# A change to a kernel

A Trainium2 kernel in raw Bass. Each change is traced through the code before it is run; then its result is given, and at the end why.

## The inputs

From the reference program:

~~~python
kernel_name = 'mk_adaln_d1_jaxref_r8_02c83b'
~~~

The reference program's inputs, by name, type and shape:

~~~text
L0_attn_x: float32 [2, 512, 512]
L0_attn_wq: float32 [512, 4096]
L0_attn_wk: float32 [512, 1024]
L0_attn_wv: float32 [512, 1024]
L0_attn_wo: float32 [4096, 512]
L0_ffn_w12: float32 [1024, 512]
L0_ffn_b12: float32 [1024]
L0_ffn_w3: float32 [512, 512]
L0_ffn_b3: float32 [512]
L0_c: float32 [2, 512]
L0_wmod: float32 [512, 3072]
~~~

## The kernel

This version passes the check below. Parts that the changes do not touch are left out, as marked.

~~~python
import concourse.bass as bass
from concourse import mybir
from contextlib import ExitStack
import numpy as np
B, T, HID = 2, 512, 512
H, KV, HD = 32, 8, 128
FF = 512
P = 128
TT = T // P
KC = HID // P
REP = H // KV
STEPS = B * REP
# ... lines 13 to 18 left out
ROWS = sum(ROW_W)
# ... lines 20 to 22 left out
def adaln_block(nc, x, wq, wk, wv, wo, w12, b12, w3, b3, c, wmod, cos_t, sin_t, mask_t, ident_t, out):
    f32, f32r, i32 = mybir.dt.float32, mybir.dt.float32r, mybir.dt.int32
    ALU, ACT = mybir.AluOpType, mybir.ActivationFunctionType
    x_tiles = x.rearrange("b (i p) f -> p (b i) f", p=P)
# ... lines 27 to 32 left out
    w12_v = w12.rearrange("(m p) k -> p m k", p=P)
    w3_v = w3.rearrange("(n p) m -> p n m", p=P)
    st = ExitStack()
    with st:
        def sb(name, shape, dt=f32):
            return st.enter_context(nc.sbuf_tensor(name, shape, dt))
        def sem(name):
            return st.enter_context(nc.semaphore(name))
        cos_sb = sb("cos_sb", [P, T])
        sin_sb = sb("sin_sb", [P, T])
        mask_sb = sb("mask_sb", [P, T])
        ident = sb("ident", [P, P])
        acc = sb("acc", [P, B * TT, HID])
        wq_raw = sb("wq_raw", [P, KC, REP * HD])
        wk_raw = sb("wk_raw", [P, KC, HD])
        wv_raw = sb("wv_raw", [P, KC, HD])
        wo_raw = sb("wo_raw", [P, REP, HID])
# ... lines 50 to 62 left out
        probs = sb("probs", [P, 2, ROWS])
        q_tmp = sb("q_tmp", [P, 2, 2, T])
        k_tmp = sb("k_tmp", [P, 2, T])
        vT = sb("vT", [P, T])
# ... lines 67 to 69 left out
        mod = sb("mod", [P, 6 * KC, B])
        one_plus = sb("one_plus", [P, 2 * KC, B])
        gate_sign = sb("gate_sign", [P, 2 * KC, B])
        gate = sb("gate", [P, 2 * KC, B])
        b12T = sb("b12T", [P, 2 * FF // P])
        neg_b1 = sb("neg_b1", [P, FF // P])
        stats = sb("stats", [P, B * TT, 6])
        moments = sb("moments", [P, B * TT, 2])
# ... lines 78 to 83 stand in the diff
        row_sum = sb("row_sum", [P, 2, TT])
        row_inv = sb("row_inv", [P, 2, TT])
        def bank(name):
            return st.enter_context(nc.psum_tensor(name, [P, 512], f32))
        s_row1, s_row20, s_row3 = bank("s_row1"), bank("s_row20"), bank("s_row3")
        t_col0, t_col13 = bank("t_col0"), bank("t_col13")
        q_bank, x_bank, o_bank = bank("q_bank"), bank("x_bank"), bank("o_bank")
# ... lines 91 to 95 left out
        tables_in, x_in, c_in, wmod_in, wmod_b_in, b_in = (
            sem("tables_in"), [sem(f"x_in{b}") for b in range(B)], sem("c_in"), sem("wmod_in"),
            sem("wmod_b_in"), sem("b_in"))
        wq_in, wk_in, wv_in, wo_in = sem("wq_in"), sem("wk_in"), sem("wv_in"), sem("wo_in")
        wq_hi, wq_lo, wk_hi, wk_lo = sem("wq_hi"), sem("wq_lo"), sem("wk_hi"), sem("wk_lo")
        wv_hi, wv_lo, wo_hi, wo_lo = sem("wv_hi"), sem("wv_lo"), sem("wo_hi"), sem("wo_lo")
# ... lines 102 to 108 stand in the diff
            sem("k_proj"), sem("k_copied"), sem("k_cos"), sem("k_sin"), sem("k_sum"), sem("k_hi"), sem("k_lo"))
        v_proj, v_copied, v_turned, v_hi, v_lo = (
            sem("v_proj"), sem("v_copied"), sem("v_turned"), sem("v_hi"), sem("v_lo"))
        q_proj, q_copied, q_cos, q_sin, q_sum, q_hi, q_lo = (
            sem("q_proj"), sem("q_copied"), sem("q_cos"), sem("q_sin"), sem("q_sum"), sem("q_hi"), sem("q_lo"))
        scores_ready, rows_maxed, negmax_ready, exp_done = (
            sem("scores_ready"), sem("rows_maxed"), sem("negmax_ready"), sem("exp_done"))
        inv_ready, probs_normed = sem("inv_ready"), sem("probs_normed")
# ... lines 117 to 129 stand in the diff
        h2T = attn
        k_flat = [k[:, :, :] for k in kT]
        v_flat = [v[:, :, :, :].rearrange("p b i d -> p b (i d)") for v in v_s]
        def x4_at(part, b, mc):
            if b == 1:
# ... lines 135 to 145 stand in the diff
                if per * g + off > 0:
                    eng.wait_ge(s, per * g + off)
            elif per + off > 0:
                eng.wait_ge(s, g * per + off)
            else:
# ... lines 151 to 160 stand in the diff
                return [w12T[s][:, u % KC, at:at + FF] for s in range(2)]
            return [w3T[s][:, u - 2 * KC, :] for s in range(2)]
        block = st.enter_context(nc.Block())
        @block.sync
        def _(sp):
            for b in range(B):
                sp.dma_start(acc[:, TT * b:TT * (b + 1), :], x_tiles[:, TT * b:TT * (b + 1), :]).then_inc(x_in[b], 16)
                if b == 0:
                    sp.dma_start(wmod_a[:, :, :], wmod_v[:, :, 0:2 * HID]).then_inc(wmod_in, 16)
            sp.dma_start(wk_raw[:, :, :], wk_v[:, :, 0:HD]).then_inc(wk_in, 16)
            sp.dma_start(wq_raw[:, :, :], wq_v[:, :, 0:REP * HD]).then_inc(wq_in, 16)
            sp.dma_start(wv_raw[:, :, :], wv_v[:, :, 0:HD]).then_inc(wv_in, 16)
# ... lines 173 to 175 left out
            sp.dma_start(wmod_a[:, :, :], wmod_v[:, :, 4 * HID:6 * HID]).then_inc(wmod_in, 16)
            sp.dma_start(wo_raw[:, :, :], wo_v[:, 0:REP, :]).then_inc(wo_in, 16)
            def next_weights(g):
                need(sp, wk_lo, 1, g, 1)
                sp.dma_start(wk_raw[:, :, :], wk_v[:, :, bass.ds((g + 1) * HD, HD)]).then_inc(wk_in, 16)
                need(sp, wq_lo, REP, g, REP)
                sp.dma_start(wq_raw[:, :, :], wq_v[:, :, bass.ds((g + 1) * (REP * HD), REP * HD)]).then_inc(wq_in, 16)
                need(sp, wv_lo, 1, g, 1)
                sp.dma_start(wv_raw[:, :, :], wv_v[:, :, bass.ds((g + 1) * HD, HD)]).then_inc(wv_in, 16)
                need(sp, wo_lo, REP, g, REP)
                sp.dma_start(wo_raw[:, :, :], wo_v[:, bass.ds((g + 1) * REP, REP), :]).then_inc(wo_in, 16)
            next_weights(0)
# ... lines 188 to 205 stand in the diff
                sp.wait_ge(y_made, w + 1)
                sp.dma_start(out_tiles[:, w, :], acc[:, w, :]).then_inc(y_stored, 16)
            sp.wait_ge(y_stored, 16 * B * TT)
        @block.tensor
        def _(pe):
            def product(dst, lhs, rhs, chunks):
                todo = [(cc, a, b) for cc in chunks for a, b in PARTS]
                for k, (cc, a, b) in enumerate(todo):
                    last = pe.matmul(dst, lhs(a, cc), rhs(b, cc), start=(k == 0), stop=(k == len(todo) - 1))
                return last
# ... lines 216 to 264 left out
            def attend(g, j):
# ... lines 266 to 269 left out
                for k, cols in enumerate(((0,), (1, 3), (2,))):
                    need(pe, pT_lo, 3 * STEPS, g, 3 * j + k + 1)
                    for jj in cols:
                        for a, bb in PARTS:
                            last = pe.matmul(o_bank[:, jj * P:T], v_s[a][:, b, jj, :],
                                             pT[bb][:, COL_AT[jj]:COL_AT[jj] + COL_W[jj]],
                                             start=(jj == 0 and (a, bb) == PARTS[0]),
                                             stop=(jj == 2 and (a, bb) == PARTS[-1]))
                last.then_inc(attn_done, 1)
            def project_out(g, b, i, dst, g_off=0):
                need(pe, attn_lo, STEPS, g, STEPS * g_off + REP * (b + 1))
# ... lines 281 to 286 stand in the diff
                for j in range(STEPS):
                    scores(g, j)
                    if not (first and j == 0):
# ... lines 290 to 295 stand in the diff
                        else:
                            need(pe, v_lo, 2, g, 1)
# ... lines 298 to 309 left out
                    if j == 3:
                        if first:
                            pe.wait_ge(mod_read, 2)
                        else:
                            free_x_after_wo(g, 0)
                        project_v(g, 1, 1)
# ... lines 316 to 326 stand in the diff
                        free_x_after_wo(g, TT)
                        project_v(g, 0, 2)
                    if not (first and j == 0):
                        attend(g, j - 1)
                    if j in (1, 2) and not first:
                        free_x_after_wo(g, -TT + 2 * (j - 1) + 1)
# ... lines 333 to 346 stand in the diff
            modulation(wmod_a, 0, KC, x_bank)
            modulation(wmod_a[:, :, HID:2 * HID], KC, KC, x_bank)
# ... lines 349 to 367 left out
            group(0, first=True)
            with pe.Fori(1, KV - 1) as g:
# ... lines 370 to 426 stand in the diff
            def link(ins):
                chain[0] += 1
                ins.then_inc(dve_chain, 1)
                dve.wait_ge(dve_chain, chain[0])
            def cosine_k(g, m_off):
                need(dve, k_copied, 2, g, m_off + 1)
                nc.vector.tensor_tensor(k_tmp[:, 0, :], k_tmp[:, 0, :], cos_sb[:, :], ALU.mult).then_inc(k_cos, 1)
            def cosine_q(g, j):
                need(dve, q_copied, STEPS, g, j + 1)
                part = q_tmp[:, j % 2, 0, :]
                nc.vector.tensor_tensor(part, part, cos_sb[:, :], ALU.mult).then_inc(q_cos, 1)
# ... lines 438 to 469 left out
            def v_low(g, b, m_off):
                need(dve, v_hi, 2, g, m_off + 1)
                nc.vector.tensor_tensor(v_flat[1][:, b, :], x_bank[:, :], v_flat[0][:, b, :].bitcast(f32),
                                        ALU.subtract).then_inc(v_lo, 1)
            def add_out(g, w, w_off, first=False, src=None):
                src = x_bank if src is None else src
                need(dve, wo_made, STEPS, g, w_off + 1)
                if first:
                    nc.vector.tensor_copy(acc[:, w, :], src[:, :]).then_inc(wo_added, 1)
                else:
                    nc.vector.tensor_tensor(acc[:, w, :], src[:, :], acc[:, w, :], ALU.add).then_inc(wo_added, 1)
            def group(g, first=False, last=False):
                for j in range(STEPS):
                    maxima(g, j)
# ... lines 484 to 489 stand in the diff
                        add_out(g, TT + 2 * (j - 1), -TT + 2 * (j - 1))
                    if j in (5, 6):
                        add_out(g, 2 * (j - 5), 2 * (j - 5), first=first)
# ... lines 493 to 496 left out
                    if first and j == 2:
                        dve.wait_ge(mod_made, 4)
                        nc.vector.tensor_copy(mod[:, 2 * KC:6 * KC, :].rearrange("p m b -> p (m b)"),
                                              x_bank[:, 4 * KC:12 * KC]).then_inc(mod_read, 1)
# ... lines 501 to 503 left out
                        for a, m in enumerate((2, 5)):
                            src = mod[:, m * KC:(m + 1) * KC, :]
# ... lines 506 to 514 left out
                    if j in (1, 2) and not first:
                        add_out(g, TT + 2 * (j - 1) + 1, -TT + 2 * (j - 1) + 1)
                    if j in (5, 6):
                        add_out(g, 2 * (j - 5) + 1, 2 * (j - 5) + 1, first=first)
                    if j == 3:
# ... lines 520 to 539 stand in the diff
            nc.vector.tensor_tensor(c_silu[:, :, :], c_silu[:, :, :], cT[:, :, :], ALU.mult).then_inc(c_ready, 1)
# ... lines 541 to 548 stand in the diff
            def modulate_x(b):
                for k in range(KC):
# ... lines 551 to 554 left out
                    nc.vector.tensor_scalar(k_tmp[:, u % 2, :], ln_banks[b][k][:, :], one_plus[:, k, b:b + 1],
                                            mod[:, k, b:b + 1], ALU.mult, ALU.add).then_inc(h_ready, 1)
# ... lines 557 to 559 left out
            nc.vector.tensor_copy(mod[:, 0:2 * KC, :].rearrange("p m b -> p (m b)"),
                                  x_bank[:, 0:4 * KC]).then_inc(mod_read, 1)
# ... lines 562 to 569 left out
            group(0, first=True)
            with dve.Fori(1, KV - 1) as g:
# ... lines 572 to 649 stand in the diff
            def split_hi(dst, src, done):
                nc.scalar.activation(dst, src, ACT.Copy).then_inc(done, 1)
            def wq_high(g, h, g_off):
                need(act, wq_in, 16, g, 16 * (g_off + 1))
                need(act, q_proj, STEPS, g, STEPS * g_off - REP + h + 1)
                split_hi(wq_s[0][:, h, :, :], wq_raw[:, :, h * HD:(h + 1) * HD], wq_hi)
# ... lines 656 to 682 left out
            half = HD // 2
# ... lines 684 to 707 left out
            def v_high(g, b, m_off):
                need(act, attn_done, STEPS, g, REP * (m_off - 1))
                need(act, v_turned, 2, g, m_off + 1)
                split_hi(v_flat[0][:, b, :], x_bank[:, :], v_hi)
            def attn_high(g, j):
                need(act, attn_done, STEPS, g, j + 1)
# ... lines 714 to 719 stand in the diff
                        probs_high(g, j - 1)
                    exponents(g, j)
                    if not (last and j + 2 >= STEPS):
                        q_copy(g, j + 2)
                    if j == 1:
# ... lines 725 to 730 stand in the diff
                        k_copy(g, 2)
                    if j == 3:
                        v_copy(g, 1)
                    if j == 7 and not last:
                        v_copy(g, 2)
                    if not (first and j == 0):
# ... lines 737 to 742 stand in the diff
                        v_high(g, 0, 2)
                    if j == 1 and not last:
# ... lines 745 to 754 stand in the diff
            for dst, src in ((ident, ident_t), (cos_sb, cos_t), (sin_sb, sin_t), (mask_sb, mask_t)):
                act.dma_start(dst[:, :], src).then_inc(tables_in, 16)
            act.dma_start(b12T[:, :], b12.rearrange("(m p) -> p m", p=P), allow_slow_non_contiguous=True).then_inc(b_in, 16)
            act.wait_ge(c_in, 32)
            nc.scalar.activation(c_exp[:, :, :], cT[:, :, :], ACT.Exp, scale=-1.0).then_inc(c_exped, 1)
# ... lines 760 to 780 left out
            group(0, first=True)
            with act.Fori(1, KV - 1) as g:
# ... lines 783 to 818 stand in the diff
                nc.gpsimd.tensor_tensor(dst, src, hi.bitcast(f32), ALU.subtract).then_inc(done, 1)
            def wq_low(g, h, g_off):
                need(pool, wq_hi, REP, g, REP * g_off + h + 1)
                split_lo(wq_s[1][:, h, :, :], wq_raw[:, :, h * HD:(h + 1) * HD], wq_s[0][:, h, :, :], wq_lo)
# ... lines 823 to 851 left out
            def group(g, first=False, last=False):
                for j in range(STEPS):
# ... lines 854 to 860 left out
                        k_turn(g, 1)
                    if j == 4 and not last:
# ... lines 863 to 877 stand in the diff
                    wq_low(0, 0, 0)
                b, k = u // KC, u % KC
# ... lines 880 to 890 left out
            q_low(0, 1)
            group(0, first=True)
# ... lines 893 to 907 stand in the diff
    wavelen = 2.0 * np.pi / inv
    smooth = (orig_max / wavelen - lo_ff) / (hi_ff - lo_ff)
# ... lines 910 to 938 left out
~~~

## The check

Each version is built for the chip and then run in the instruction-level simulator with its race detector on. The run must end, and the outputs must be finite and agree with the reference within bounds. A version can fail by a data race, a semaphore race, a deadlock, NaN or inf, wrong values, a read of memory that it has not written, or a refusal by the build. The simulator fills memory that was never written with NaN and refuses most reads of bytes that still belong to an earlier tile.

## Change 1, to the kernel above

~~~diff
--- before.py
+++ after.py
@@ -78,6 +78,7 @@
         rstd = sb("rstd", [P, B * TT, 1])
         var_eps = sb("var_eps", [P, B * TT, 1])
         newton = sb("newton", [P, B * TT, 1])
+        shift = sb("shift", [P, B * TT, 1])
         wait_mark = sb("wait_mark", [P, 2, 3])
         row_max = sb("row_max", [P, 2, TT])
         neg_max = sb("neg_max", [P, 2, TT])
@@ -102,7 +103,7 @@
         dve_chain = sem("dve_chain")
         c_exped, c_ready, mod_made, mod_read, mod_ready = (
             sem("c_exped"), sem("c_ready"), sem("mod_made"), sem("mod_read"), sem("mod_ready"))
-        moments_ready = sem("moments_ready")
+        stats_made, moments_ready, norm_ready = sem("stats_made"), sem("moments_ready"), sem("norm_ready")
         x_normed, x_turned, h_ready, h_hi, h_lo = (
             sem("x_normed"), sem("x_turned"), sem("h_ready"), sem("h_hi"), sem("h_lo"))
         k_proj, k_copied, k_cos, k_sin, k_sum, k_hi, k_lo = (
@@ -117,13 +118,16 @@
         pT_turned, pT_hi, pT_lo = sem("pT_turned"), sem("pT_hi"), sem("pT_lo")
         attn_done, attn_hi, attn_lo = sem("attn_done"), sem("attn_hi"), sem("attn_lo")
         wo_made, wo_added = sem("wo_made"), sem("wo_added")
-        w12_in, w3_in, f_turned, f_hi, f_lo = sem("w12_in"), sem("w3_in"), sem("f_turned"), sem("f_hi"), sem("f_lo")
+        w12_in, w3_in = [sem(f"w12_in{i}") for i in range(2)], sem("w3_in")
+        f_turned, f_hi, f_lo = sem("f_turned"), sem("f_hi"), sem("f_lo")
         gate_wide, gate_turned, gate_copied = sem("gate_wide"), sem("gate_turned"), sem("gate_copied")
         xr_in = [sem(f"xr_in{i}") for i in range(2)]
-        x_used, x1_normed, h2_turned, h2_ready, h2_hi, h2_lo = (
-            sem("x_used"), sem("x1_normed"), sem("h2_turned"), sem("h2_ready"), sem("h2_hi"), sem("h2_lo"))
-        b3_in, up_made, e_made, u_made, x4_made, x4_hi, x4_lo = (
-            sem("b3_in"), sem("up_made"), sem("e_made"), sem("u_made"), sem("x4_made"), sem("x4_hi"), sem("x4_lo"))
+        x_gated, x1_made, x1_normed, h2_turned, h2_ready, h2_hi, h2_lo = (
+            sem("x_gated"), sem("x1_made"), sem("x1_normed"), sem("h2_turned"), sem("h2_ready"), sem("h2_hi"),
+            sem("h2_lo"))
+        b3_in, gate_b3, x1_b3, up_made, e_made, x4_made, x4_hi, x4_lo = (
+            sem("b3_in"), sem("gate_b3"), sem("x1_b3"), sem("up_made"), sem("e_made"), sem("x4_made"), sem("x4_hi"),
+            sem("x4_lo"))
         down_made, y_made, y_stored = sem("down_made"), sem("y_made"), sem("y_stored")
         w12T = hT
         w3T = [w[:, :, :, :].rearrange("p r k d -> p r (k d)") for w in wq_s]
@@ -135,11 +139,11 @@
                 return wo_s[part][:, mc, :]
             return (k_flat, v_flat)[mc // 2][part][:, mc % 2, :]
         xn2 = q_tmp[:, :, :, :].rearrange("p s c t -> p (s c) t")
-        h2_tmp = k_tmp
         x_ring = [wk_raw[:, :, :].rearrange("p k d -> p (k d)"), wv_raw[:, :, :].rearrange("p k d -> p (k d)")]
-        p_flat = probs[:, :, :].rearrange("p s n -> p (s n)")
-        gate_w = [[p_flat[:, (2 * a + b) * HID:(2 * a + b + 1) * HID] for b in range(B)] for a in range(2)]
-        b3_w = p_flat[:, 4 * HID:5 * HID]
+        h2_tmp = [probs[:, 0, i * T:(i + 1) * T] for i in range(2)]
+        gate_w = [[k_tmp[:, 0, :], k_tmp[:, 1, :]], [cos_sb[:, :], sin_sb[:, :]]]
+        b3_w = vT[:, :]
+        gate_b3_w = [mask_sb[:, :], vT[:, :]]
         PARTS = [(0, 0), (0, 1), (1, 0)]
         def need(eng, s, per, g, off):
             if isinstance(g, int):
@@ -151,10 +155,13 @@
                 assert per * (KV - 2) + off <= 0
         def head(j):
             return j // STEPS, j % STEPS // REP, j % REP
-        h2_banks = [t_col13, q_bank, x_bank, o_bank]
-        up_banks = [s_row1, s_row20, s_row3, t_col0]
-        up_raw = [wq_raw[:, :, :], wo_raw[:, :, :]]
-        up_tmp = [(up_raw[s][:, 0, :], up_raw[s][:, 1, :]) for s in range(2)]
+        ln2_banks = [[s_row20, s_row3, q_bank, x_bank], [t_col0, t_col13, s_row1, o_bank]]
+        up_banks = [(s_row20, s_row3), (q_bank, x_bank)]
+        out_banks = [t_col0, t_col13, s_row1, o_bank]
+        up_tmp = [(wo_raw[:, 2 * i, :], wo_raw[:, 2 * i + 1, :]) for i in range(2)]
+        y_tmp = [wq_raw[:, i, :] for i in range(TT)]
+        f_banks = [q_bank] * 3 + [x_bank, q_bank] * 4 + [x_bank]
+        f_before = [max([v for v in range(u) if f_banks[v] is f_banks[u]], default=None) for u in range(3 * KC)]
         def f_place(u):
             if u < 2 * KC:
                 at = (u // KC) * FF
@@ -188,18 +195,19 @@
             with sp.Fori(1, KV - 1) as g:
                 next_weights(g)
             sp.wait_ge(wq_lo, REP * KV)
-            sp.dma_start(wq_raw[:, :, :], w12_v[:, 0:4, :]).then_inc(w12_in, 16)
+            sp.dma_start(wq_raw[:, :, :], w12_v[:, 0:4, :]).then_inc(w12_in[0], 16)
+            sp.wait_ge(wk_lo, KV)
+            sp.dma_start(x_ring[0], x_tiles[:, 0, :]).then_inc(xr_in[0], 16)
+            sp.wait_ge(wv_lo, KV)
+            sp.dma_start(x_ring[1], x_tiles[:, 1, :]).then_inc(xr_in[1], 16)
             sp.wait_ge(wo_lo, REP * KV)
-            sp.dma_start(wo_raw[:, :, :], w12_v[:, 4:8, :]).then_inc(w12_in, 16)
-            for w in range(B * TT):
-                if w == 0:
-                    sp.wait_ge(wk_lo, KV)
-                if w == 1:
-                    sp.wait_ge(wv_lo, KV)
-                if w >= 2:
-                    sp.wait_ge(x_used, w - 1)
+            sp.dma_start(wo_raw[:, :, :], w12_v[:, 4:8, :]).then_inc(w12_in[1], 16)
+            sp.wait_ge(v_turned, 2 * KV)
+            sp.dma_start(b3_w, b3.rearrange("(a n) -> a n", a=1).to_broadcast([P, HID])).then_inc(b3_in, 16)
+            for w in range(2, B * TT):
+                sp.wait_ge(x1_made, w - 1)
                 sp.dma_start(x_ring[w % 2], x_tiles[:, w, :]).then_inc(xr_in[w % 2], 16)
-                if w == 1:
+                if w == 3:
                     sp.wait_ge(f_turned, KC)
                     sp.dma_start(wq_raw[:, :, :], w3_v).then_inc(w3_in, 16)
             for w in range(B * TT):
@@ -281,6 +289,20 @@
                 need(pe, wo_lo, REP, g, REP * (g_off + 1))
                 product(dst, lambda a, h: attn[a][:, REP * b + h, i * P:(i + 1) * P],
                         lambda a, h: wo_s[a][:, h, :], range(REP)).then_inc(wo_made, 1)
+            def turn_gate(n, bank, src):
+                pe.wait_ge(gate_wide, n + 1)
+                for k in range(KC):
+                    last = pe.transpose(bank[:, k * P:(k + 1) * P], src[:, k * P:(k + 1) * P], ident[:, :])
+                last.then_inc(gate_turned, 1)
+            def turn_f(u):
+                if f_before[u] is not None:
+                    pe.wait_ge(f_lo, f_before[u] + 1)
+                src, rows = ((wq_raw, u), (wo_raw, u - KC), (wq_raw, u - 2 * KC))[u // KC]
+                if u % KC == 0:
+                    pe.wait_ge((*w12_in, w3_in)[u // KC], 16)
+                for i in range(4):
+                    last = pe.transpose(f_banks[u][:, i * P:(i + 1) * P], src[:, i, rows * P:(rows + 1) * P], ident[:, :])
+                last.then_inc(f_turned, 1)
             def free_x_after_wo(g, w_off):
                 need(pe, wo_added, STEPS, g, w_off)
             def group(g, first=False, last=False):
@@ -290,6 +312,13 @@
                         turn_probs(g, j - 1)
                     if not (last and j + 2 >= STEPS):
                         project_q(g, j + 2)
+                    if last and j == 6:
+                        need(pe, q_copied, STEPS, g, STEPS)
+                        turn_f(0)
+                    if last and j == 7:
+                        turn_f(2)
+                        free_x_after_wo(g, TT)
+                        turn_f(3)
                     if j == 0:
                         if first:
                             need(pe, v_lo, 2, g, 1)
@@ -316,11 +345,14 @@
                     if j == 4 and not last:
                         need(pe, v_lo, 2, g, 2)
                         project_k(g, 0, 2)
+                    if j == 4 and last:
+                        need(pe, v_lo, 2, g, 2)
+                        turn_gate(0, x_bank, gate_w[0][0])
                     if j in (5, 6):
                         if j == 5 and not last:
                             need(pe, k_copied, 2, g, 3)
                         if j == 5 and last:
-                            need(pe, v_lo, 2, g, 2)
+                            pe.wait_ge(gate_copied, 2)
                         free_x_after_wo(g, 2 * (j - 5))
                         project_out(g, 0, 2 * (j - 5), x_bank[:, :])
                     if j == 7 and not last:
@@ -333,14 +365,16 @@
                         project_out(g, 1, 2 * (j - 1) + 1, x_bank[:, :], g_off=-1)
                     if j == 3:
                         turn_v(g, 1)
+                    if j == 4 and last:
+                        pe.wait_ge(gate_copied, 1)
+                        turn_gate(1, x_bank, gate_w[0][1])
                     if j in (5, 6):
                         free_x_after_wo(g, 2 * (j - 5) + 1)
                         project_out(g, 0, 2 * (j - 5) + 1, x_bank[:, :])
                     if j == 7 and not last:
                         turn_v(g, 2)
-                    if j == 7 and last:
-                        free_x_after_wo(g, TT)
-                        need(pe, q_copied, STEPS, g, STEPS)
+                    if last and j >= 6:
+                        turn_f((1, 4)[j - 6])
             pe.wait_ge(tables_in, 64)
             pe.wait_ge(c_ready, 1)
             pe.wait_ge(wmod_in, 16)
@@ -370,57 +404,64 @@
                 group(g)
             group(KV - 1, last=True)
             turn_probs(KV - 1, STEPS - 1, final=True)
-            def turn_f(u, src):
-                if u >= 2:
-                    pe.wait_ge(f_lo, u - 1)
-                for i in range(4):
-                    last = pe.transpose((q_bank, x_bank)[u % 2][:, i * P:(i + 1) * P], src(i), ident[:, :])
-                last.then_inc(f_turned, 1)
-            pe.wait_ge(w12_in, 32)
-            for u in range(KC):
-                turn_f(u, lambda i: wq_raw[:, i, u * P:(u + 1) * P])
+            for b in range(B):
+                turn_gate(B + b, ln2_banks[0][b], gate_w[1][b])
+            for u in range(5, 2 * KC):
+                turn_f(u)
             attend(KV - 1, STEPS - 1)
-            for u in range(KC):
-                turn_f(KC + u, lambda i: wo_raw[:, i, u * P:(u + 1) * P])
-            pe.wait_ge(pT_lo, 3 * STEPS * KV)
-            out_banks = [s_row1, s_row20, s_row3, t_col0]
+            def turn_x1(b):
+                pe.wait_ge(x1_normed, TT * (b + 1))
+                for k in range(KC):
+                    for i in range(TT):
+                        last = pe.transpose(ln2_banks[b][k][:, i * P:(i + 1) * P], xn2[:, i, k * P:(k + 1) * P], ident[:, :])
+                    last.then_inc(h2_turned, 1)
+            turn_f(2 * KC)
+            turn_f(2 * KC + 1)
             for i in range(TT):
                 project_out(KV - 1, 1, i, out_banks[i][:, :])
-            pe.wait_ge(w3_in, 16)
-            for u in range(4):
-                turn_f(2 * KC + u, lambda i: wq_raw[:, i, u * P:(u + 1) * P])
-            for a in range(2):
-                for b in range(B):
-                    pe.wait_ge(gate_wide, B * a + b + 1)
-                    if B * a + b >= 1:
-                        pe.wait_ge(gate_copied, B * a + b)
-                    for k in range(KC):
-                        last = pe.transpose(o_bank[:, k * P:(k + 1) * P], xn2[:, k, 0:P], ident[:, :])
-                    last.then_inc(gate_turned, 1)
-            pe.wait_ge(f_lo, 3 * KC)
-            pe.wait_ge(gate_copied, 2 * B)
-            for b in range(B):
-                pe.wait_ge(x1_normed, TT * (b + 1))
-                if b == 1:
-                    pe.wait_ge(y_made, TT)
-                for k in range(KC):
+                if i == 0:
+                    turn_f(2 * KC + 2)
+                    turn_f(2 * KC + 3)
+                if i == 2:
+                    pe.wait_ge(f_lo, 3 * KC)
+                    pe.wait_ge(gate_copied, 2 * B)
+                    turn_x1(0)
+            def up(b, m):
+                u = TT * b + m
+                if u >= 2:
+                    pe.wait_ge(x4_made, u - 1)
+                for half in range(2):
+                    col = half * FF + m * P
+                    todo = [(k, a, bb) for k in range(KC) for a, bb in PARTS]
+                    for n, (k, a, bb) in enumerate(todo):
+                        if m == 0 and half == 0 and (a, bb) == PARTS[0]:
+                            pe.wait_ge(h2_lo, KC * b + k + 1)
+                        last = pe.matmul(up_banks[u % 2][half][:, :], w12T[a][:, k, col:col + P],
+                                         h2T[bb][:, REP * b + k, :], start=(n == 0), stop=(n == len(todo) - 1))
+                    last.then_inc(up_made, 1)
+            def down(b):
+                for ms in (range(FF // P - 1), [FF // P - 1]):
+                    pe.wait_ge(x4_lo, KC * b + ms[-1] + 1)
                     for i in range(TT):
-                        last = pe.transpose(h2_banks[k][:, i * P:(i + 1) * P], xn2[:, i, k * P:(k + 1) * P], ident[:, :])
-                    last.then_inc(h2_turned, 1)
-                pe.wait_ge(h2_lo, KC * (b + 1))
-                if b == 0:
+                        for m in ms:
+                            for a, bb in PARTS:
+                                last = pe.matmul(out_banks[i][:, :], x4_at(a, b, m)[:, i * P:(i + 1) * P], w3T[bb][:, m, :],
+                                                 start=(m == 0 and (a, bb) == PARTS[0]),
+                                                 stop=(m == FF // P - 1 and (a, bb) == PARTS[-1]))
+                        if len(ms) == 1:
+                            last.then_inc(down_made, 1)
+            for m in range(FF // P):
+                up(0, m)
+                if m == 2:
                     pe.wait_ge(wo_added, STEPS * KV)
-                for m in range(FF // P):
-                    if TT * b + m >= 2:
-                        pe.wait_ge(x4_made, TT * b + m - 1)
-                    for half in range(2):
-                        col = half * FF + m * P
-                        product(up_banks[2 * (m % 2) + half][:, :], lambda a, k: w12T[a][:, k, col:col + P],
-                                lambda a, k: h2T[a][:, REP * b + k, :], range(KC)).then_inc(up_made, 1)
-                pe.wait_ge(x4_lo, KC * (b + 1))
-                for i in range(TT):
-                    product(h2_banks[i][:, :], lambda a, m: x4_at(a, b, m)[:, i * P:(i + 1) * P],
-                            lambda a, m: w3T[a][:, m, :], range(FF // P)).then_inc(down_made, 1)
+                    turn_x1(1)
+            up(1, 0)
+            pe.wait_ge(h2_ready, B * KC)
+            down(0)
+            for m in range(1, FF // P):
+                up(1, m)
+            pe.wait_ge(y_made, TT)
+            down(1)
         @block.vector
         def _(dve):
             chain = [0]
@@ -484,6 +525,9 @@
                     if not (first and j == 0):
                         probs_low(g, j - 1)
                     normalise(g, j)
+                    if last and j >= 6:
+                        for u in ((0,), (2, 3))[j - 6]:
+                            f_low(u)
                     if not (last and j + 2 >= STEPS):
                         cosine_q(g, j + 2)
                     if j in (1, 2) and not first:
@@ -520,20 +564,47 @@
                         v_low(g, 1, 1)
                     if j == 7 and not last:
                         v_low(g, 0, 2)
-            def layer_norm_stats(w, src):
-                link(nc.vector.bn_stats(stats[:, w, :], src))
-                nc.vector.bn_aggr(moments[:, w, :], stats[:, w, :]).then_inc(moments_ready, 1)
+                    if last and j == 3:
+                        dve.wait_ge(k_lo, 2 * KV)
+                        for b in range(B):
+                            spread_gate(0, b)
+                    if last and j == 6:
+                        f_low(1)
+                        dve.wait_ge(q_sum, STEPS * KV)
+                        for b in range(B):
+                            spread_gate(1, b)
+                        for w in range(2):
+                            x1_stats(w)
+                    if last and j == 7:
+                        f_low(4)
+            def moments_of(b, done):
+                dve.wait_ge(stats_made, TT * done)
+                for w in range(TT * b, TT * (b + 1)):
+                    last = nc.vector.bn_aggr(moments[:, w, :], stats[:, w, :])
+                last.then_inc(moments_ready, 1)
+                dve.wait_ge(moments_ready, done)
             def norm_scale(b, done):
-                dve.wait_ge(moments_ready, done)
+                moments_of(b, done)
                 w = slice(TT * b, TT * (b + 1))
                 v, y, t = var_eps[:, w, :], rstd[:, w, :], newton[:, w, :]
                 link(nc.vector.tensor_scalar(v, moments[:, w, 1:2], EPS, None, ALU.add))
                 link(nc.vector.tensor_scalar(y.bitcast(i32), v.bitcast(i32), -0.5, float(0x5f3759df), ALU.mult, ALU.add))
                 for _ in range(3):
                     link(nc.vector.tensor_tensor(t, y, y, ALU.mult))
-                    link(nc.vector.tensor_tensor(t, t, v, ALU.mult))
-                    link(nc.vector.tensor_scalar(t, t, -0.5, 1.5, ALU.mult, ALU.add))
-                    link(nc.vector.tensor_tensor(y, y, t, ALU.mult))
+                    link(nc.vector.scalar_tensor_tensor(out=t, in0=t, scalar=-0.5, in1=v, op0=ALU.mult, op1=ALU.mult))
+                    link(nc.vector.scalar_tensor_tensor(out=y, in0=t, scalar=1.5, in1=y, op0=ALU.add, op1=ALU.mult))
+                nc.vector.scalar_tensor_tensor(out=shift[:, w, :], in0=moments[:, w, 0:1], scalar=-1.0, in1=y,
+                                               op0=ALU.mult, op1=ALU.mult).then_inc(norm_ready, 1)
+            def f_low(u):
+                dve.wait_ge(f_hi, u + 1)
+                dst = f_place(u)
+                nc.vector.tensor_tensor(dst[1], f_banks[u][:, :], dst[0].bitcast(f32), ALU.subtract).then_inc(f_lo, 1)
+            def spread_gate(a, b):
+                nc.vector.tensor_copy(gate_w[a][b].rearrange("p (k t) -> p k t", k=KC),
+                                      gate[:, a * KC:(a + 1) * KC, b:b + 1].to_broadcast([P, KC, P])).then_inc(gate_wide, 1)
+            def x1_stats(w):
+                dve.wait_ge(x1_made, w + 1)
+                nc.vector.bn_stats(stats[:, w, :], acc[:, w, :]).then_inc(stats_made, 1)
             dve.wait_ge(c_exped, 1)
             link(nc.vector.tensor_scalar(c_exp[:, :, :], c_exp[:, :, :], 1.0, None, ALU.add))
             link(nc.vector.reciprocal(c_silu[:, :, :], c_exp[:, :, :]))
@@ -541,8 +612,8 @@
             def norm_x(b):
                 dve.wait_ge(x_in[b], 16)
                 for w in range(TT * b, TT * (b + 1)):
-                    layer_norm_stats(w, acc[:, w, :])
-                norm_scale(b, TT * (b + 1))
+                    nc.vector.bn_stats(stats[:, w, :], acc[:, w, :]).then_inc(stats_made, 1)
+                norm_scale(b, b + 1)
                 for w in range(TT * b, TT * (b + 1)):
                     nc.vector.tensor_scalar(acc[:, w, :], acc[:, w, :], moments[:, w, 0:1], rstd[:, w, :],
                                             ALU.subtract, ALU.mult).then_inc(x_normed, 1)
@@ -572,78 +643,50 @@
                 group(g)
             group(KV - 1, last=True)
             probs_low(KV - 1, STEPS - 1)
-            def f_low(u):
-                dve.wait_ge(f_hi, u + 1)
-                dst, bnk = f_place(u), (q_bank, x_bank)[u % 2]
-                nc.vector.tensor_tensor(dst[1], bnk[:, :], dst[0].bitcast(f32), ALU.subtract).then_inc(f_lo, 1)
-            for u in range(KC):
+            for u in range(5, 2 * KC):
                 f_low(u)
             attn_low(KV - 1, STEPS - 1)
-            for u in range(KC, 2 * KC):
-                f_low(u)
-            for i, src in enumerate([s_row1, s_row20, s_row3, t_col0]):
-                add_out(KV - 1, TT + i, TT + i, src=src)
-            for u in range(2 * KC, 3 * KC):
-                f_low(u)
-            for a in range(2):
-                for b in range(B):
-                    if B * a + b >= 1:
-                        dve.wait_ge(gate_turned, B * a + b)
-                    for k in range(KC):
-                        last = nc.vector.tensor_scalar(xn2[:, k, 0:P], ident[:, :], 0.0, gate[:, a * KC + k, b:b + 1],
-                                                       ALU.mult, ALU.add)
-                    last.then_inc(gate_wide, 1)
-            dve.wait_ge(gate_copied, 2 * B)
-            dve.wait_ge(b3_in, 16)
-            def second_norm(b):
-                for w in range(TT * b, TT * (b + 1)):
-                    link(nc.vector.tensor_tensor(acc[:, w, :], acc[:, w, :], gate_w[0][b], ALU.mult))
-                    dve.wait_ge(xr_in[w % 2], 16 * (w // 2 + 1))
-                    nc.vector.tensor_tensor(acc[:, w, :], acc[:, w, :], x_ring[w % 2], ALU.add).then_inc(x_used, 1)
-                    dve.wait_ge(x_used, w + 1)
-                    layer_norm_stats(w, acc[:, w, :])
-                norm_scale(b, TT * (B + b + 1))
-                for w in range(TT * b, TT * (b + 1)):
-                    if b == 1:
-                        dve.wait_ge(h2_turned, KC)
-                    nc.vector.tensor_scalar(xn2[:, w % TT, :], acc[:, w, :], moments[:, w, 0:1], rstd[:, w, :],
-                                            ALU.subtract, ALU.mult).then_inc(x1_normed, 1)
-            def modulate_x1(b):
-                for k in range(KC):
-                    u = KC * b + k
-                    dve.wait_ge(h2_turned, u + 1)
-                    if u >= 2:
-                        dve.wait_ge(h2_lo, u - 1)
-                    nc.vector.tensor_scalar(h2_tmp[:, u % 2, :], h2_banks[k][:, :], one_plus[:, KC + k, b:b + 1],
-                                            mod[:, 3 * KC + k, b:b + 1], ALU.mult, ALU.add).then_inc(h2_ready, 1)
-            def gate_up(b):
-                for m in range(FF // P):
-                    u = TT * b + m
-                    e, r = up_tmp[u % 2]
-                    x1b, x2b = up_banks[2 * (m % 2)], up_banks[2 * (m % 2) + 1]
-                    dve.wait_ge(e_made, u + 1)
-                    link(nc.vector.tensor_scalar(e, e, 1.0, None, ALU.add))
-                    link(nc.vector.reciprocal(r, e))
-                    link(nc.vector.scalar_tensor_tensor(out=e, in0=x1b[:, :], scalar=b12T[:, m:m + 1], in1=r,
-                                                        op0=ALU.add, op1=ALU.mult))
-                    dve.wait_ge(up_made, 2 * (u + 1))
-                    nc.vector.scalar_tensor_tensor(out=r, in0=x2b[:, :], scalar=b12T[:, KC + m:KC + m + 1], in1=e,
-                                                   op0=ALU.add, op1=ALU.mult).then_inc(x4_made, 1)
+            x1_stats(2)
+            x1_stats(3)
+            f_low(2 * KC)
+            f_low(2 * KC + 1)
+            norm_scale(0, B + 1)
+            for i in range(TT):
+                add_out(KV - 1, TT + i, TT + i, src=out_banks[i])
+                if i == 0:
+                    f_low(2 * KC + 2)
+                    f_low(2 * KC + 3)
+                if i >= 1:
+                    x1_stats(TT + i - 1)
+            def gate_up(u):
+                m = u % TT
+                e, r = up_tmp[u % 2]
+                x1b, x2b = up_banks[u % 2]
+                dve.wait_ge(e_made, u + 1)
+                link(nc.vector.tensor_scalar(e, e, 1.0, None, ALU.add))
+                link(nc.vector.reciprocal(r, e))
+                link(nc.vector.scalar_tensor_tensor(out=e, in0=x1b[:, :], scalar=b12T[:, m:m + 1], in1=r,
+                                                    op0=ALU.add, op1=ALU.mult))
+                dve.wait_ge(up_made, 2 * (u + 1))
+                nc.vector.scalar_tensor_tensor(out=r, in0=x2b[:, :], scalar=b12T[:, KC + m:KC + m + 1], in1=e,
+                                               op0=ALU.add, op1=ALU.mult).then_inc(x4_made, 1)
             def finish(b):
+                if b == 1:
+                    dve.wait_ge(y_made, TT)
                 for i in range(TT):
                     w = TT * b + i
-                    tmp = up_tmp[i % 2][0]
                     dve.wait_ge(down_made, w + 1)
-                    link(nc.vector.tensor_tensor(tmp, h2_banks[i][:, :], b3_w, ALU.add))
-                    link(nc.vector.tensor_tensor(tmp, tmp, gate_w[1][b], ALU.mult))
-                    nc.vector.tensor_tensor(acc[:, w, :], acc[:, w, :], tmp, ALU.add).then_inc(y_made, 1)
-            second_norm(0)
-            modulate_x1(0)
-            second_norm(1)
+                    link(nc.vector.tensor_tensor(y_tmp[i], out_banks[i][:, :], gate_w[1][b], ALU.mult))
+                    dve.wait_ge(x1_b3, w + 1)
+                    nc.vector.tensor_tensor(acc[:, w, :], acc[:, w, :], y_tmp[i], ALU.add).then_inc(y_made, 1)
             gate_up(0)
+            x1_stats(2 * TT - 1)
+            norm_scale(1, B + 2)
+            for u in range(1, TT + 1):
+                gate_up(u)
             finish(0)
-            modulate_x1(1)
-            gate_up(1)
+            for u in range(TT + 1, 2 * TT):
+                gate_up(u)
             finish(1)
         @block.scalar
         def _(act):
@@ -714,6 +757,12 @@
                 if j >= 0:
                     need(act, wo_made, STEPS, g, TT * (j // REP - 1))
                 split_hi(attn[0][:, j % STEPS, :], o_bank[:, :], attn_hi)
+            def f_high(u):
+                act.wait_ge(f_turned, u + 1)
+                split_hi(f_place(u)[0], f_banks[u][:, :], f_hi)
+            def gate_copy(n, bank):
+                act.wait_ge(gate_turned, n + 1)
+                split_hi(gate_w[n // B][n % B], bank[:, :], gate_copied)
             def group(g, first=False, last=False):
                 for j in range(STEPS):
                     if not (first and j == 0):
@@ -725,6 +774,11 @@
                         k_high(g, 1, 1)
                     if j == 5 and not last:
                         k_high(g, 0, 2)
+                    if last and j == 4:
+                        gate_copy(0, x_bank)
+                    if last and j >= 6:
+                        for u in ((0,), (2, 3))[j - 6]:
+                            f_high(u)
                     if j == 0:
                         k_copy(g, 1)
                     if j == 4 and not last:
@@ -737,6 +791,10 @@
                         attn_high(g, j - 1)
                     if not (last and j + 2 >= STEPS):
                         q_high(g, j + 2)
+                    if last and j == 4:
+                        gate_copy(1, x_bank)
+                    if last and j >= 6:
+                        f_high((1, 4)[j - 6])
                     if j == 3:
                         v_high(g, 1, 1)
                     if j == 7 and not last:
@@ -745,10 +803,10 @@
                         wk_high(g, 1)
                     if j == 5 and not last:
                         wv_high(g, 1)
-                    if 3 <= j <= 6 and not last:
-                        wq_high(g, j - 3, 1)
-                    if j in (3, 4):
-                        for r in range(2 * (j - 3), 2 * (j - 3) + 2):
+                    if j >= 4 and not last:
+                        wq_high(g, j - 4, 1)
+                    if j == 3:
+                        for r in range(REP):
                             wo_high(g, r, first)
             act.dma_start(cT[:, :, 0], c[0, :].rearrange("(k p) -> p k", p=P), allow_slow_non_contiguous=True).then_inc(c_in, 16)
             act.dma_start(cT[:, :, 1], c[1, :].rearrange("(k p) -> p k", p=P), allow_slow_non_contiguous=True).then_inc(c_in, 16)
@@ -783,36 +841,49 @@
                 group(g)
             group(KV - 1, last=True)
             probs_high(KV - 1, STEPS - 1)
-            def f_high(u):
-                act.wait_ge(f_turned, u + 1)
-                split_hi(f_place(u)[0], (q_bank, x_bank)[u % 2][:, :], f_hi)
-            for u in range(KC):
+            for b in range(B):
+                gate_copy(B + b, ln2_banks[0][b])
+            for u in range(5, 2 * KC):
                 f_high(u)
             attn_high(KV - 1, STEPS - 1)
-            for u in range(KC, 3 * KC):
+            for u in range(2 * KC, 3 * KC):
                 f_high(u)
-            act.wait_ge(pT_turned, 3 * STEPS * KV)
-            act.dma_start(b3_w, b3.rearrange("(a n) -> a n", a=1).to_broadcast([P, HID])).then_inc(b3_in, 16)
-            for a in range(2):
-                for b in range(B):
-                    act.wait_ge(gate_turned, B * a + b + 1)
-                    split_hi(gate_w[a][b], o_bank[:, :], gate_copied)
-            for b in range(B):
+            def norm_x1(b):
+                act.wait_ge(norm_ready, B + b + 1)
+                if b == 1:
+                    act.wait_ge(h2_turned, KC)
+                for w in range(TT * b, TT * (b + 1)):
+                    nc.scalar.activation(xn2[:, w % TT, :], acc[:, w, :], ACT.Identity, bias=shift[:, w, :],
+                                         scale=rstd[:, w, :]).then_inc(x1_normed, 1)
+            def modulate_x1(b):
                 for k in range(KC):
                     u = KC * b + k
+                    act.wait_ge(h2_turned, u + 1)
+                    if u >= 2:
+                        act.wait_ge(h2_lo, u - 1)
+                    nc.scalar.activation(h2_tmp[u % 2], ln2_banks[b][k][:, :], ACT.Identity,
+                                         bias=mod[:, 3 * KC + k, b:b + 1],
+                                         scale=one_plus[:, KC + k, b:b + 1]).then_inc(h2_ready, 1)
                     act.wait_ge(h2_ready, u + 1)
-                    split_hi(h2T[0][:, REP * b + k, :], h2_tmp[:, u % 2, :], h2_hi)
-                for m in range(FF // P):
-                    u = TT * b + m
-                    act.wait_ge(up_made, 2 * u + 1)
-                    if u >= 2:
-                        act.wait_ge(x4_lo, u - 1)
-                    if b == 1 and m < 2:
-                        act.wait_ge(y_made, TT)
-                    nc.scalar.activation(up_tmp[u % 2][0], up_banks[2 * (m % 2)][:, :], ACT.Exp,
-                                         bias=neg_b1[:, m:m + 1], scale=-1.0).then_inc(e_made, 1)
-                    act.wait_ge(x4_made, u + 1)
-                    split_hi(x4_at(0, b, m), up_tmp[u % 2][1], x4_hi)
+                    split_hi(h2T[0][:, REP * b + k, :], h2_tmp[u % 2], h2_hi)
+            def up_exp(u):
+                act.wait_ge(up_made, 2 * u + 1)
+                if u >= 2:
+                    act.wait_ge(x4_lo, u - 1)
+                nc.scalar.activation(up_tmp[u % 2][0], up_banks[u % 2][0][:, :], ACT.Exp,
+                                     bias=neg_b1[:, u % TT:u % TT + 1], scale=-1.0).then_inc(e_made, 1)
+            norm_x1(0)
+            modulate_x1(0)
+            up_exp(0)
+            for u in range(B * TT):
+                if u + 1 < B * TT:
+                    up_exp(u + 1)
+                act.wait_ge(x4_made, u + 1)
+                split_hi(x4_at(0, u // TT, u % TT), up_tmp[u % 2][1], x4_hi)
+                if u == 0:
+                    norm_x1(1)
+                if u == 1:
+                    modulate_x1(1)
         @block.gpsimd
         def _(pool):
             def split_lo(dst, src, hi, done):
@@ -863,15 +934,25 @@
                         k_turn(g, 2)
                     if not (last and j + 2 >= STEPS):
                         q_low(g, j + 2)
+                    if last and j >= 6:
+                        first_residual(2 * (j - 6))
+                        first_residual(2 * (j - 6) + 1)
                     if j == 1 and not last:
                         wk_low(g, 1)
                     if j == 5 and not last:
                         wv_low(g, 1)
-                    if 3 <= j <= 6 and not last:
-                        wq_low(g, j - 3, 1)
-                    if j in (3, 4):
-                        for r in range(2 * (j - 3), 2 * (j - 3) + 2):
+                    if j >= 4 and not last:
+                        wq_low(g, j - 4, 1)
+                    if j == 3:
+                        for r in range(REP):
                             wo_low(g, r)
+            def first_residual(w):
+                pool.wait_ge(wo_added, STEPS * (KV - 1) + w + 1)
+                pool.wait_ge(gate_copied, w // TT + 1)
+                nc.gpsimd.tensor_tensor(acc[:, w, :], acc[:, w, :], gate_w[0][w // TT], ALU.mult).then_inc(x_gated, 1)
+                pool.wait_ge(x_gated, w + 1)
+                pool.wait_ge(xr_in[w % 2], 16 * (w // 2 + 1))
+                nc.gpsimd.tensor_tensor(acc[:, w, :], acc[:, w, :], x_ring[w % 2], ALU.add).then_inc(x1_made, 1)
             wk_low(0, 0)
             for u in range(B * KC):
                 if u == KC:
@@ -893,15 +974,46 @@
             with pool.Fori(1, KV - 1) as g:
                 group(g)
             group(KV - 1, last=True)
-            for b in range(B):
-                for k in range(KC):
-                    u = KC * b + k
-                    pool.wait_ge(h2_hi, u + 1)
-                    split_lo(h2T[1][:, REP * b + k, :], h2_tmp[:, u % 2, :], h2T[0][:, REP * b + k, :], h2_lo)
-                for m in range(FF // P):
-                    u = TT * b + m
-                    pool.wait_ge(x4_hi, u + 1)
-                    split_lo(x4_at(1, b, m), up_tmp[u % 2][1], x4_at(0, b, m), x4_lo)
+            def h2_low(u):
+                pool.wait_ge(h2_hi, u + 1)
+                place = REP * (u // KC) + u % KC
+                split_lo(h2T[1][:, place, :], h2_tmp[u % 2], h2T[0][:, place, :], h2_lo)
+            def x4_low(u):
+                pool.wait_ge(x4_hi, u + 1)
+                split_lo(x4_at(1, u // TT, u % TT), up_tmp[u % 2][1], x4_at(0, u // TT, u % TT), x4_lo)
+            def gate_bias(b):
+                if b == 0:
+                    pool.wait_ge(rows_maxed, 3 * STEPS * KV)
+                    pool.wait_ge(gate_copied, 2 * B)
+                    pool.wait_ge(b3_in, 16)
+                else:
+                    pool.wait_ge(gate_b3, 1)
+                nc.gpsimd.tensor_tensor(gate_b3_w[b], b3_w, gate_w[1][b], ALU.mult).then_inc(gate_b3, 1)
+            def add_bias(w):
+                pool.wait_ge(x1_normed, w + 1)
+                pool.wait_ge(gate_b3, w // TT + 1)
+                nc.gpsimd.tensor_tensor(acc[:, w, :], acc[:, w, :], gate_b3_w[w // TT], ALU.add).then_inc(x1_b3, 1)
+            for w in range(TT, 2 * TT - 1):
+                first_residual(w)
+            for k in range(KC):
+                h2_low(k)
+            first_residual(2 * TT - 1)
+            gate_bias(0)
+            x4_low(0)
+            add_bias(0)
+            add_bias(1)
+            x4_low(1)
+            add_bias(2)
+            add_bias(3)
+            for k in range(KC):
+                h2_low(KC + k)
+            x4_low(2)
+            gate_bias(1)
+            x4_low(3)
+            for i in range(TT):
+                add_bias(TT + i)
+            for u in range(TT, 2 * TT):
+                x4_low(u)
 def rope_tables():
     theta, factor, hi_ff, lo_ff, orig_max = 500000.0, 8.0, 4.0, 1.0, 1024
     inv = 1.0 / theta ** (np.arange(0, HD, 2, dtype=np.float64) / HD)
~~~

### Trace

1. Hunks in order.
   - 78: new `shift` [P,8,1].
   - 102 and 117: semaphores `stats_made`, `norm_ready`, two `w12_in`, `x_gated`, `x1_made`, `gate_b3`, `x1_b3`.
   - 135 and 151: `h2_tmp` moves to `probs` slot 0, `gate_w` to `k_tmp`/`cos_sb`/`sin_sb`, `b3_w` to `vT`, `gate_b3_w` to `mask_sb`/`vT`, `y_tmp` to `wq_raw`; new bank lists and `f_before`.
   - 188: SP loads reordered.
   - 281–333: PE turns gates and `turn_f` 0–4 inside the last group.
   - 370: PE tail rewritten.
   - 484–572: DVE `f_low`, `spread_gate` and `x1_stats` move into the group; Newton is fused; tail rewritten.
   - 714–783: ACT copies, `norm_x1`, `modulate_x1`, `up_exp`; `wq_high` at j 4–7, `wo_high` at j 3.
   - 863 and 893: Pool does the residual, gate bias and bias adds.

2. Space and semaphores. `shift` adds 32 bytes per partition, and `h2_tmp` needs 1024 of `probs`' slot width. Rows of 1 to 4 tiles give 1280. The total cannot be formed, but growth is tiny.

3. Does moving `wq_high`/`wq_low` to j 4–7 starve the projections? `project_q(g, 8)` at PE j=6 needs head 0 (made at j=4), step 9 at j=7 needs head 1 (j=5), and heads 2 and 3 are needed at j=0 and 1 of the next group (made at j=6 and 7). `wq_high` waits `q_proj` >= 8g+5+h, reached at PE j=2+h. Producers always lead. `wo_*` at j=3 follows the last `project_out` at j=2; the waits inside `wo_high` are left out.

4. Attention gates. DVE, last j=3, waits `k_lo` 16 and writes `k_tmp`. Scores(4) needs that k and DVE's `maxima(4)` comes later, so the wait cannot depend on itself. PE j=4 waits `v_lo` 2g+2, then `turn_gate(0, x_bank, ...)` waits `gate_wide` 1. ACT copies back after `gate_turned` 1, and PE's second turn waits `gate_copied` 1. `project_out` at j=5 waits `gate_copied` 2. ACT's `q_copy(6)` precedes its gate copy just as PE's `project_q(6)` precedes the turn. `x_bank` is handed over at each use.

5. Weight turns. `f_banks` has 3+8+1 = 12 entries: q,q,q,x,q,x,q,x,q,x,q,x. `f_before`: 1→0, 2→1, 3→None, 4→2, 5→3, and so on to 11→9.
   - PE j=6: turn 0 after `q_copied` 64, turn 1 after `f_lo` 1. ACT does 0 then 1, DVE likewise.
   - PE j=7: turn 2 (`f_lo` 2), turn 3 after `wo_added` 60, turn 4 (`f_lo` 3). ACT's `exponents(7)` precedes `f_high(2)`, so DVE's `normalise(7)` is not held.
   - `w12T` is `hT`, whose last projection was at PE j=5; the Trainium skill's TensorE page says matmuls complete in program order, so `f_turned` covers those reads.

6. Can DVE's `x1_stats(0)`, `x1_stats(1)` at j=6 hang? Pool needs `wo_added` 57 and 58 (DVE j=5), `gate_copied` 1, and `xr_in` 16. SP issues both ring loads after `wq_lo` 32, `wk_lo` 8 and `wv_lo` 8, all finished in the preceding group. Later loads wait `x1_made` w-1, which is the residual w-2 in that slot. Before w=2, SP waits `wo_lo` 32 and `v_turned` 16, both met at j=3. At w=3, `f_turned` 4 precedes the w3 load and comes in PE j=7. No cycle.

7. Output gates. DVE rewrites `cos_sb`/`sin_sb` after `q_sum` 64. PE turns them into `s_row20`/`s_row3` after the last `turn_probs`, whose probabilities need exp of step 7. The body of `turn_probs` is left out, so where column 2 is placed cannot be read; nothing printed puts it in those two banks.

8. Tail order up to the first normalisation. PE: turns 5–7, `attend(7)` (`pT_lo` 192), turns 8 and 9, `project_out` 0, turns 10 and 11, `project_out` 1 and 2, `turn_x1(0)`, `project_out` 3. DVE: lows 5–7, `attn_low`, stats 2 and 3, lows 8 and 9, `norm_scale(0,3)`, `add_out` 0, lows 10 and 11, then the rest. Turn 10 needs `f_lo` 9 and turn 11 `f_lo` 10, both before `add_out` 0. `norm_scale` needs `stats_made` 12 (8 from `norm_x`, 4 new). `norm_ready` becomes 3, as `norm_x1(0)` waits. Matching orders; no hang.

9. Newton: t=y², t=-0.5·t·v, y=(t+1.5)·y, the same values. Each is linked before `shift` = -mean·y. ACT's scale·x+bias with [P,1] operands is a form that the Trainium skill's ScalarE page describes.

10. Banks in the tail. `turn_x1(0)` waits `f_lo` 12 (q, x) and `gate_copied` 4 (s_row20, s_row3). `up(0,0)` overwrites `s_row20` only after `h2_lo` 1, hence after ACT read it; half 1 follows `h2_lo` 4. `turn_x1(1)` into t_col0, t_col13, s_row1 and o_bank waits `wo_added` 64. `down(0)` waits `h2_ready` 8. `down(1)` waits `y_made` 4. The four down sums lie open in four different banks, so no `first_mm` clears another.

11. Cross-engine walk of the up phase. Pool: residuals 4–6, `h2_low` 0–3, residual 7, `gate_bias(0)`, `x4_low(0)`. Residual 6 needs `add_out` 2, whose `project_out` precedes `turn_x1(0)`. ACT u=0: `up_exp(1)` needs `up_made` 3, split 0, then `norm_x1(1)` needs `norm_ready` 4; DVE reaches it after `gate_up(0)` and residual 7.
   ACT u=1: `up_exp(2)` needs `x4_lo` 1, then split 1 and `modulate_x1(1)`; its third item needs `h2_lo` 5, which Pool gives after `x4_low(1)` and biases 2 and 3. PE `up(1,0)` needs `x4_made` 3, whose exp was already issued. `down(0)` needs `x4_lo` 3 then 4; the exp of u=4 needs `up_made` 9, from before `down(0)`. DVE runs `gate_up(4)` before `finish(0)`, and `up(1,1)` needs only `x4_made` 4. At the end `down(1)` gets `x4_lo` 8. It terminates.

12. Is `h2T` overwritten while `project_out(…, 3)` reads it? Batch 0 fills heads 0–3; that product reads 4–7. Batch 1 is written after `turn_x1(1)`, later on PE. x4 of batch 1 goes to `wo_s`, read last by the same product. Closed.

13. `acc` and bias. `add_bias(w)` waits `x1_normed` w+1, so ACT has read x1; `finish` waits `x1_b3` w+1. Sum: x1 + gate·b3 + gate·down, the old value distributed. `gate_bias(0)` waits `rows_maxed` 192 and `b3_in`; `gate_bias(1)` waits `gate_b3` 1 before it overwrites `vT`. `y_tmp` in `wq_raw` follows all w3 turns through `down_made`. `xn2` for batch 1 waits `h2_turned` 4.

14. Weighing: no fault is found in the printed lines. The riskiest access is the gate turn into `s_row20`/`s_row3` just after the last scores; `turn_probs(KV - 1, STEPS - 1, final=True)` ahead of it closes it as far as it can be read. The next is `up(0,0)` into `s_row20`, closed by `pe.wait_ge(h2_lo, KC * b + k + 1)`. The forecast is a pass, with the omitted helper bodies as the residual doubt.

Verdict before the run: it passes the check (chance of passing: 80 in 100).

### Result

The version passed the check.

## Why change 1 passed

A near version failed with a semaphore race:

~~~text
SemaphoreRace: PE (I-2197) waits for semaphore $166 w12_in >= 16, which can be met by SP (I-107) (incremented it to 16) and also by SP (I-113) (incremented it to 32): on hardware the wait may pass after either.
~~~

From that version to this one:

~~~diff
--- before.py
+++ after.py
@@ -119,5 +119,6 @@
         attn_done, attn_hi, attn_lo = sem("attn_done"), sem("attn_hi"), sem("attn_lo")
         wo_made, wo_added = sem("wo_made"), sem("wo_added")
-        w12_in, w3_in, f_turned, f_hi, f_lo = sem("w12_in"), sem("w3_in"), sem("f_turned"), sem("f_hi"), sem("f_lo")
+        w12_in, w3_in = [sem(f"w12_in{i}") for i in range(2)], sem("w3_in")
+        f_turned, f_hi, f_lo = sem("f_turned"), sem("f_hi"), sem("f_lo")
         gate_wide, gate_turned, gate_copied = sem("gate_wide"), sem("gate_turned"), sem("gate_copied")
         xr_in = [sem(f"xr_in{i}") for i in range(2)]
@@ -195,5 +196,5 @@
                 next_weights(g)
             sp.wait_ge(wq_lo, REP * KV)
-            sp.dma_start(wq_raw[:, :, :], w12_v[:, 0:4, :]).then_inc(w12_in, 16)
+            sp.dma_start(wq_raw[:, :, :], w12_v[:, 0:4, :]).then_inc(w12_in[0], 16)
             sp.wait_ge(wk_lo, KV)
             sp.dma_start(x_ring[0], x_tiles[:, 0, :]).then_inc(xr_in[0], 16)
@@ -201,5 +202,5 @@
             sp.dma_start(x_ring[1], x_tiles[:, 1, :]).then_inc(xr_in[1], 16)
             sp.wait_ge(wo_lo, REP * KV)
-            sp.dma_start(wo_raw[:, :, :], w12_v[:, 4:8, :]).then_inc(w12_in, 16)
+            sp.dma_start(wo_raw[:, :, :], w12_v[:, 4:8, :]).then_inc(w12_in[1], 16)
             sp.wait_ge(v_turned, 2 * KV)
             sp.dma_start(b3_w, b3.rearrange("(a n) -> a n", a=1).to_broadcast([P, HID])).then_inc(b3_in, 16)
@@ -299,5 +300,5 @@
                 src, rows = ((wq_raw, u), (wo_raw, u - KC), (wq_raw, u - 2 * KC))[u // KC]
                 if u % KC == 0:
-                    pe.wait_ge((w12_in, w12_in, w3_in)[u // KC], (16, 32, 16)[u // KC])
+                    pe.wait_ge((*w12_in, w3_in)[u // KC], 16)
                 for i in range(4):
                     last = pe.transpose(f_banks[u][:, i * P:(i + 1) * P], src[:, i, rows * P:(rows + 1) * P], ident[:, :])
~~~

The easiest place to break is the first weight turn. The kernel before the change waited once, `pe.wait_ge(w12_in, 32)`, a total that needs both SP loads. The change splits this: `turn_f(0)` now runs at j=6 of the last group and needs only the load into `wq_raw`, while `turn_f(4)` needs the one into `wo_raw`.

The near version kept one semaphore with thresholds 16 and 32. Its message says PE's wait for `w12_in >= 16` can be met by I-107 (to 16) and by I-113 (to 32); these are likely the `wq_raw` and `wo_raw` loads. Between them SP waits for `wk_lo`, `wv_lo` and `wo_lo`, but nothing makes the second load follow PE's wait or the first load's completion.

The passing lines increment `w12_in[0]` and `w12_in[1]`, and `pe.wait_ge((*w12_in, w3_in)[u // KC], 16)` waits for each load's own full count. The deciding rule, that one wait must not be reachable by either of two unordered increments alone, comes from the message. The Trainium skill's DMA page gives the chip's side: engines finish independently, so two loads in flight on one semaphore can fill a count before the first has landed. Such a stale read was not run here.

The trace in hindsight. The forecast was right. Steps 5 to 13 carried it; recounted, their figures hold, among them 12 entries in `f_banks`, `f_lo` 9 and 10 before turns 10 and 11, `stats_made` 12, `up_made` 9 and `x4_lo` 8.

The spot where the near version failed was not traced: step 1 lists "two `w12_in`", but step 5 checks bank order without asking which load meets the wait of 16.

Step 2's "1280" rests on the left-out `ROW_W`, step 7 on the left-out body of `turn_probs`, and step 3 leaves the waits in `wo_high` open. The pass settles for the simulator that these did no harm in this run.

To carry over. When one wait for the total of several DMA loads is split into earlier waits for each load, check that each partial threshold can be met by only one load: give each load its own semaphore, or order the later load after the wait or after the earlier load's completion.
